# A change to a kernel

A Trainium2 kernel in raw Bass. Each change is traced through the code before it is run; then its result is given, and at the end why.

## The inputs

The reference program's inputs, by name, type and shape:

~~~text
x: float32 [16, 224, 512]
ctx_1024: float32 [16, 750, 512]
L0_xattn_Wq: float32 [512, 512]
L0_xattn_bq: float32 [512]
L0_xattn_Wk: float32 [512, 512]
L0_xattn_bk: float32 [512]
L0_xattn_Wv: float32 [512, 512]
L0_xattn_bv: float32 [512]
L0_xattn_Wo: float32 [512, 512]
L0_xattn_bo: float32 [512]
L0_ffn_w_gate: float32 [1408, 512]
L0_ffn_w_up: float32 [1408, 512]
L0_ffn_w_down: float32 [512, 1408]
~~~

## The kernel

This version passes the check below. Parts that the changes do not touch are left out, as marked.

~~~python
import concourse.bass as bass
from concourse import mybir
from contextlib import ExitStack
F32 = mybir.dt.float32
F32R = mybir.dt.float32r
U32 = mybir.dt.uint32
ALU = mybir.AluOpType
ACT = mybir.ActivationFunctionType
AX = mybir.AxisListType
P = 128
D = 512
KC = D // P
DK = 32
HG = P // DK
NG = D // P
SQ = 224
QH = SQ // 2
SK = 750
KT = 6
KW = SK // KT
SKP = (KT - 1) * KW + P + 1
KSPLIT = (0, 376, SK)
SHIFT = 3 * DK
STK = SHIFT + HG
F = 1408
FC = F // P
CH = (0, 512, 1024, F)
BLK = 16
WU = 2 * FC + FC
EPS = 1e-5
PASSES = ((0, 0), (0, 1), (1, 0))
EXP_MASK = 0x7F800000
SIGN_MASK = 0x80000000
KEEP_MASK = 0xFFE00000
TIE = 2.25 - 2.0 ** -22
QSTEPS = 11
def reached(engine, sem, count):
    if not isinstance(count, int) or count > 0:
        engine.wait_ge(sem, count)
FFN_SLOTS = (0, 1, 3)
PLACES = {
    "max": (0.3, 0.31, 1.3, 2.3, 2.31, 3.3, 4.3, 4.31, 5.3, 6.3, 6.31, 7.3, 8.3, 8.31, 9.3, 10.3),
    "shift": (7.4, 11.4), "pv": (5.1, 9.1), "pv_last": 1.1,
    "sum": 8.1, "inverse": (8.2, 8.25), "heads": 8.28, "heads_hi": 9.2, "sum_lo": 10.2,
    "k": (4.8, 5.8), "k_lo": (5.85, 6.85), "q": 6.8, "q_lo": 7.8, "v": (8.8, 10.8, 11.8),
    "out": (2.6, 3.6), "ctx": (0.6, 1.6, 2.6, 3.6), "xt": (2.7, 3.7), "xt_lo": (3.75, 4.75),
    "norm": (5.6, 6.6), "norm2": (8.6, 9.6), "load": 2.6, "load_res": 6.6, "add_bias": 11.9,
    "ffn_quant": (3.5, 4.5, 4.51, 5.5, 6.5, 7.5, 8.5, 9.5, 10.5, 11.5, 11.51), "ffn_store": 11.6,
}
SLOT_PLACES = (
# ... lines 51 to 155 left out
def slot_units(g, first, last):
    at = PLACES | SLOT_PLACES[g]
    placed = [(float(i), ("score", g, i // 4, i % 4)) for i in range(12)]
    def add(where, *units):
        places = where if isinstance(where, tuple) else (where,)
        placed.extend(zip(places, units))
    ahead = not (last and g == NG - 1)
    if ahead:
        add(0.1, ("stack_low", g + 1))
        add(0.12, ("stack", g + 1))
        add(at["max"], *[("max", g + 1, n) for n in range(16)])
        add(at["shift"], *[("shift", g + 1, n) for n in range(2)])
    add(at["pv"], ("pv", g, 0), ("pv", g, 1))
    if not (first and g == 0):
        add(at["pv_last"], ("pv", g - 1, 2))
        add(at["inverse"], ("inverse", g - 1, 0), ("inverse", g - 1, 1))
        add(at["heads"], ("heads", g - 1))
# ... lines 173 to 202 left out
def batch_units(first, last):
    return [u for g in range(NG) for u in slot_units(g, first, last)]
def start_units():
    units = [("load_x", 0), ("load_w", 0), ("load_ctx", 0), ("load_w", 1), ("load_w", 2), ("load_w", 3)]
    units += [("norm", 0, 0), ("norm", 0, 1), ("norm2", 0, 0), ("norm2", 0, 1)]
    units += [("split_w", 0)] + [("ctx", 0, c) for c in range(KC)] + [("split_w", 1), ("need_w", 0)]
    units += [("k", 0, 0), ("xt", 0, 0), ("k_lo", 0, 0), ("xt_lo", 0, 0), ("xt", 0, 1), ("k", 0, 1)]
    units += [("xt_lo", 0, 1), ("need_w", 1), ("k_lo", 0, 1), ("q", 0), ("mask_q", 0), ("q_lo", 0)]
    units += [("stack_low", 0), ("stack", 0), ("split_w", 2)]
    m = [("max", 0, n) for n in range(16)]
    v = [("v", 0, 0, n) for n in range(KT)]
    units += m[0:2] + [("k", 1, 0)] + m[2:4] + [("k", 1, 1)] + m[4:5] + [("k_lo", 1, 0)] + m[5:6]
    units += [("q", 1), ("mask_q", 1), ("k_lo", 1, 1)] + m[6:8] + [("q_lo", 1), ("split_w", 3), ("need_w", 3)]
    units += v[0:1] + m[8:10] + v[1:2] + [("shift", 0, 0)] + m[10:12] + v[2:3] + m[12:14] + v[3:4] + m[14:15]
    return units + v[4:5] + m[15:16] + v[5:6] + [("shift", 0, 1)]
END_UNITS = [("pv", 3, 2), ("inverse", 3, 0), ("inverse", 3, 1), ("heads", 3), ("heads_hi", 3), ("sum_lo", 3), ("out", 0, 0), ("out", 0, 1)]
def attention(nc, ctx, dram, ident, ln_consts, x1, ffn_raw, ffn_quant, batches):
    def sb(name, shape, dt=F32):
        return ctx.enter_context(nc.sbuf_tensor(name, shape, dt))
    def bank(name):
        return ctx.enter_context(nc.psum_tensor(name, [P, 512], F32))
    def sem(name):
        return ctx.enter_context(nc.semaphore(name))
    w_hi_lo = [[sb(f"w{n}_{h}", [P, KC, D], F32R) for h in ("hi", "lo")] for n in ("k", "q", "v", "o")]
    W_K, W_Q, W_V, W_O = range(4)
    kstack = [sb(f"kstack{i}", [STK, HG, SKP], F32R) for i in range(2)]
    ctx_hi = sb("ctx_hi", [P, KC, SKP], F32R)
    ctx_lo = sb("ctx_lo", [P, KC, SKP], F32R)
    ones = sb("ones", [P, DK])
    biases = sb("biases", [P, 3, KC])
    bo_rows = sb("bo_rows", [QH, D])
    ctx_raw = sb("ctx_raw", [P, KC, SK])
    ctx_part = (ctx_hi, ctx_lo)
    qstack = [sb(f"qstack{i}", [STK, HG, SQ], F32R) for i in range(2)]
    k_low = sb("k_low", [P, SK], F32R)
    k_part = [[sb(f"k_high{i}", [P, SK], F32R), k_low] for i in range(2)]
    q_masked = [sb(f"q_masked{i}", [P, HG, SQ], F32R) for i in range(2)]
    q_part = [[sb(f"q_part{i}{h}", [P, SQ], F32R) for h in range(2)] for i in range(2)]
# ... lines 241 to 267 left out
    made = {n: sem(f"{n}_made") for n in names}
    exp_done = sem("exp_done")
    hi_done = {n: sem(f"{n}_hi_done") for n in ("k", "q", "xt", "ctx", "sum")}
# ... lines 271 to 279 left out
    pow_steps = sem("ln_pow_steps")
# ... lines 281 to 284 left out
    x_loaded = sem("x_loaded")
    res_loaded = sem("res_loaded")
    x1_stored = sem("x1_stored")
    stacked = [sem(f"stacked{i}") for i in range(2)]
    low_stacked = sem("low_stacked")
    neg_zeroed = sem("neg_max_zeroed")
    mask_zeroed = sem("q_mask_zeroed")
    masked = [sem(f"q_masked{i}") for i in range(2)]
    fw_loaded = sem("fw_share_loaded")
    small_loaded = sem("small_loaded")
    w_loaded = [sem(f"w_loaded{n}") for n in range(4)]
    w_hi_done = sem("w_hi_done")
    w_lo_done = sem("w_lo_done")
    consts_made = sem("consts_made")
    ident_made = sem("ident_made")
    pads_zeroed = sem("pads_zeroed")
    ones_stacked = sem("ones_stacked")
    fw_steps = sem("fw_quant_steps")
    fw_stored = sem("fw_share_stored")
    STACK_DMAS = 5 * HG
    def index_of(unit, b):
        kind = unit[0]
        if kind == "v":
            return ((b + unit[1]) * 2 + unit[2]) * KT + unit[3]
        per = {"score": 12, "max": 16, "shift": 2, "k": 2, "q": 1, "pv": 3, "sum": 1}
        if kind in per:
            place = unit[2] * 4 + unit[3] if kind == "score" else unit[2] if len(unit) > 2 else 0
            return (b * NG + unit[1]) * per[kind] + place
        return (b + unit[1]) * {"xt": 2, "out": 2, "ctx": KC}[kind] + unit[2]
    def count(b, *unit):
        return index_of(unit, b) + 1
    def stack_count(b, t):
        return (b * (NG // 2) + t // 2 + 1) * 16 * STACK_DMAS
    def mask_count(b, t):
        return (b * (NG // 2) + t // 2 + 1) * 16 * HG
    def low_count(b, t):
        return (b * NG + t + 1) * 16 * HG
    def freed(engine, unit, b):
        kind = unit[0]
        done = {"k": lo_done["k"], "q": lo_done["q"], "xt": lo_done["xt"], "v": v_copied, "out": x1_done,
                "max": max_reduced, "shift": shift_copied}[kind]
        reached(engine, done, count(b, *unit))
    def phases(engine, body):
        body(0, start_units(), [None, None], [None, None])
        v_end = [("v", 0, 0, KT - 2), ("v", 0, 0, KT - 1)]
        m_end = [("max", 0, 15), ("shift", 0, 1)]
        body(0, batch_units(True, False), list(v_end), list(m_end))
        with engine.Fori(1, batches - 1) as b:
            body(b, batch_units(False, False), list(v_end), list(m_end))
        v_last = [("v", 0, 1, KT - 2), ("v", 0, 1, KT - 1)]
        body(batches - 1, batch_units(False, True), list(v_end), list(m_end))
        body(batches - 1, END_UNITS, v_last, [None, None])
    block = ctx.enter_context(nc.Block())
    @block.tensor
    def _(pe):
        def body(b, units, proj_last, max_last):
            proj = mx = 0
            for u in units:
# ... lines 343 to 355 left out
                if kind == "k":
# ... lines 357 to 361 left out
                    for c in range(KC):
                        for ws, cs in PASSES:
                            last = nc.tensor.matmul(out[:, 0:hi - lo], w_hi_lo[W_K][ws][:, c, g * P:(g + 1) * P],
                                                    ctx_part[cs][:, c, lo:hi], start=(n == 0), stop=(n == 11))
                            n += 1
                    last.then_inc(made["k"], 1)
                elif kind == "q":
                    g = t % NG
# ... lines 370 to 372 left out
                    for c in range(KC):
                        for ws, cs in PASSES:
                            last = nc.tensor.matmul(out[:, 0:SQ], w_hi_lo[W_Q][ws][:, c, g * P:(g + 1) * P],
                                                    xt_part[cs][:, c, :], start=(n == 0), stop=(n == 11))
                            n += 1
                    last.then_inc(made["q"], 1)
                elif kind == "v":
                    half, kt = u[2], u[3]
                    n = 0
                    for c in range(KC):
                        for cs, ws in PASSES:
# ... lines 384 to 386 left out
                            n += 1
                    last.then_inc(made["v"], 1)
                elif kind == "xt":
                    reached(pe, xn_done, 2 * (b + t) + u[2] + 1)
                    for c in range(KC):
                        last = nc.tensor.transpose(out[:, c * QH:(c + 1) * QH], xn[:, u[2], c * P:(c + 1) * P],
                                                   ident[0:QH, 0:QH])
                    last.then_inc(made["xt"], 1)
                elif kind == "out":
                    reached(pe, lo_done["sum"], count(b, "sum", NG * t + 3))
                    n = 0
                    for g in range(NG):
                        for os_, ws in PASSES:
                            last = nc.tensor.matmul(out[0:QH, :], o_part[os_][:, g, u[2] * QH:(u[2] + 1) * QH],
                                                    w_hi_lo[W_O][ws][:, g, :], start=(n == 0), stop=(n == 11))
                            n += 1
                    last.then_inc(made["out"], 1)
                elif kind == "max":
                    half, j, kh = u[2] // 8, u[2] % 8 // 2, u[2] % 2
                    if u[2] == 0:
                        reached(pe, hi_done["k"], count(b, "k", t, 1))
                        reached(pe, masked[t % 2], mask_count(b, t))
                    lo, hi = KSPLIT[kh], KSPLIT[kh + 1]
                    nc.tensor.matmul(out[0:QH, 0:hi - lo], q_masked[t % 2][:, j, half * QH:(half + 1) * QH],
                                     k_part[t % 2][0][:, lo:hi], start=True, stop=True).then_inc(made["max"], 1)
                elif kind == "shift":
                    reached(pe, max_negated, count(b, "shift", t, u[2]))
                    nc.tensor.transpose(out[:, 0:QH], neg_max[:, u[2], :],
                                        ident[0:QH, 0:QH]).then_inc(made["shift"], 1)
                elif kind == "score":
                    p, j = u[2], u[3]
                    if p == 0 and j == 0:
                        reached(pe, stacked[t % 2], stack_count(b, t))
                        reached(pe, low_stacked, low_count(b, t))
                        reached(pe, shift_copied, count(b, "shift", t, 1))
                    reached(pe, exp_done, count(b, "score", t, p, j) - 2)
                    for k in range(2):
                        kt = 2 * p + k
                        last = nc.tensor.matmul(score_bank[j % 2][:, k * SQ:(k + 1) * SQ],
                                                kstack[t % 2][0:STK, j, kt * KW:kt * KW + P],
                                                qstack[t % 2][:, j, :], start=True, stop=True)
                    last.then_inc(made["score"], 1)
                elif kind == "pv":
                    p = u[2]
# ... lines 431 to 435 left out
                    for k in range(2):
# ... lines 437 to 443 left out
                        for j in range(HG):
                            last = nc.tensor.matmul(pv_bank[t % 2][j * DK:(j + 1) * DK, SQ:2 * SQ], ones[0:KW, :],
                                                    probs[p][:, j, k, :], start=False, stop=(kt == KT - 1),
                                                    skip_group_check=True)
                    last.then_inc(made["pv"], 1)
                elif kind == "need_w":
                    pe.wait_ge(w_lo_done, t + 1)
# ... lines 451 to 456 left out
    def _(act):
        def body(b, units, proj_last, max_last):
            proj = mx = 0
            for u in units:
# ... lines 461 to 467 left out
                if kind == "score":
                    p, j = u[2], u[3]
                    act.wait_ge(made["score"], count(b, *u))
                    if j == 0:
                        reached(act, made["pv"], count(b, "pv", t - 1, p))
                    nc.scalar.activation(probs[p][:, j, :, :], score_bank[j % 2][0:KW, 0:2 * SQ].rearrange(
                        "p (k q) -> p k q", k=2), ACT.Exp, scale=float(DK) ** -0.5).then_inc(exp_done, 1)
                elif kind == "k":
                    lo, hi = KSPLIT[u[2]], KSPLIT[u[2] + 1]
                    act.wait_ge(made["k"], count(b, *u))
                    if u[2] == 0:
                        reached(act, stacked[t % 2], stack_count(b, t - 2))
                        reached(act, made["max"], count(b, "max", t - 2, 15))
                    nc.scalar.activation(k_part[t % 2][0][:, lo:hi], src[:, 0:hi - lo], ACT.Identity,
                                         bias=biases[:, 1, t % NG:t % NG + 1]).then_inc(hi_done["k"], 1)
                elif kind == "q":
                    act.wait_ge(made["q"], count(b, *u))
                    nc.scalar.activation(q_part[t % 2][0][:, :], src[:, 0:SQ], ACT.Identity,
                                         bias=biases[:, 0, t % NG:t % NG + 1]).then_inc(hi_done["q"], 1)
                elif kind == "v":
                    act.wait_ge(made["v"], count(b, *u))
                    if u[3] % 3 == 0:
                        reached(act, made["pv"], count(b, "pv", NG * (t - 1) + 2 * u[2] + 1, 2))
                    nc.scalar.activation(values[:, u[2], u[3], :], src[0:KW, 0:256], ACT.Copy).then_inc(v_copied, 1)
                elif kind == "xt":
                    act.wait_ge(made["xt"], count(b, *u))
                    reached(act, made["q"], count(b, "q", NG * t - 1))
                    nc.scalar.activation(xt_part[0][:, :, u[2] * QH:(u[2] + 1) * QH],
                                         src[:, 0:KC * QH].rearrange("p (c q) -> p c q", c=KC),
                                         ACT.Copy).then_inc(hi_done["xt"], 1)
                elif kind == "ctx":
                    reached(act, ctx_loaded, 16 * (b + t + 1))
# ... lines 500 to 502 left out
                    nc.scalar.activation(ctx_hi[:, u[2], 0:SK], ctx_raw[:, u[2], :], ACT.Copy)\
                        .then_inc(hi_done["ctx"], 1)
                elif kind == "shift":
                    act.wait_ge(made["shift"], count(b, *u))
                    row = mbank[SHIFT:STK, 0:QH].unsqueeze(1).to_broadcast([HG, HG, QH])
                    nc.scalar.activation(qstack[t % 2][SHIFT:STK, :, u[2] * QH:(u[2] + 1) * QH], row,
                                         ACT.Copy).then_inc(shift_copied, 1)
                elif kind == "heads_hi":
                    reached(act, normalized, count(b, "sum", t))
                    if t % NG == 0:
                        reached(act, made["out"], count(b, "out", t // NG - 1, 1))
                    nc.scalar.activation(o_part[0][:, t % NG, :], heads[:, :], ACT.Identity,
                                         bias=biases[:, 2, t % NG:t % NG + 1]).then_inc(hi_done["sum"], 1)
                elif kind == "split_w":
                    act.wait_ge(w_loaded[t], 16)
# ... lines 518 to 522 left out
        for par in range(2):
            nc.scalar.activation(kstack[par][SHIFT:STK, :, :], ident[SHIFT:STK, SHIFT:STK].unsqueeze(2).to_broadcast(
                [HG, HG, SKP]), ACT.Copy).then_inc(ones_stacked, 1)
        act.wait_ge(small_loaded, 64)
        phases(act, body)
    @block.vector
    def _(dve):
        def body(b, units, proj_last, max_last):
            proj = mx = 0
            where = {}
            for u in units:
# ... lines 534 to 540 left out
                if kind == "max":
                    half, j, kh = u[2] // 8, u[2] % 8 // 2, u[2] % 2
                    dve.wait_ge(made["max"], count(b, *u))
                    nc.vector.tensor_reduce(row_max[:, half, j, kh:kh + 1], mbank[0:QH, 0:KSPLIT[kh + 1] - KSPLIT[kh]],
                                            AX.X, ALU.max).then_inc(max_reduced, 1)
                    if u[2] % 8 == 7:
                        dve.wait_ge(max_reduced, count(b, *u))
# ... lines 548 to 550 left out
                elif kind == "k_lo":
                    k = ("k", t, u[2])
                    lo, hi = KSPLIT[u[2]], KSPLIT[u[2] + 1]
                    dve.wait_ge(hi_done["k"], count(b, *k))
                    if u[2] == 0:
                        reached(dve, stacked[t % 2], stack_count(b, t - 2))
# ... lines 557 to 561 left out
                elif kind == "q_lo":
                    dve.wait_ge(hi_done["q"], count(b, "q", t))
                    nc.vector.scalar_tensor_tensor(q_part[t % 2][1][:, :], where[("q", t)][:, 0:SQ],
                                                   biases[:, 0, t % NG:t % NG + 1],
                                                   q_part[t % 2][0][:, :].bitcast(F32), ALU.add,
                                                   ALU.subtract).then_inc(lo_done["q"], 1)
                elif kind == "xt_lo":
                    k = ("xt", t, u[2])
                    dve.wait_ge(hi_done["xt"], count(b, *k))
                    part = slice(u[2] * QH, (u[2] + 1) * QH)
                    nc.vector.tensor_tensor(xt_part[1][:, :, part],
# ... lines 573 to 575 left out
                elif kind == "ctx":
                    dve.wait_ge(hi_done["ctx"], count(b, *u))
                    nc.vector.tensor_tensor(ctx_lo[:, u[2], 0:SK], ctx_raw[:, u[2], :],
                                            ctx_hi[:, u[2], 0:SK].bitcast(F32), ALU.subtract)\
# ... lines 580 to 585 left out
                elif kind == "heads":
                    dve.wait_ge(inverted, 2 * count(b, "sum", t))
                    nc.vector.tensor_tensor(heads[:, :], pv_bank[t % 2][:, 0:SQ], heads[:, :],
                                            ALU.mult).then_inc(normalized, 1)
                elif kind == "sum_lo":
                    dve.wait_ge(hi_done["sum"], count(b, "sum", t))
                    nc.vector.scalar_tensor_tensor(o_part[1][:, t % NG, :], heads[:, :],
                                                   biases[:, 2, t % NG:t % NG + 1],
# ... lines 594 to 610 left out
                elif kind == "norm2":
                    n = 2 * (b + t) + u[2]
                    dve.wait_ge(pow_steps, 2 * n + 2)
                    nc.vector.tensor_scalar(xn[:, u[2], :], xn[:, u[2], :], mean_var[:, u[2], 0:1],
                                            rstd[:, u[2]:u[2] + 1], ALU.subtract, ALU.mult).then_inc(xn_done, 1)
                elif kind == "out":
                    dve.wait_ge(made["out"], count(b, *u))
                    reached(dve, bias_added, 2 * (b + t) + u[2] + 1)
                    nc.vector.tensor_tensor(res[:, u[2], :], where[u][0:QH, :], res[:, u[2], :],
                                            ALU.add).then_inc(x1_done, 1)
                elif kind == "split_w":
                    dve.wait_ge(w_hi_done, t + 1)
                    nc.vector.tensor_tensor(w_hi_lo[t][1][:, :, :], w_raw[t],
                                            w_hi_lo[t][0][:, :, :].bitcast(F32), ALU.subtract).then_inc(w_lo_done, 1)
        nc.vector.memset(neg_max[:, :, :], 0.0).then_inc(neg_zeroed, 1)
        nc.vector.memset(ones[:, :], 1.0).then_inc(consts_made, 1)
        nc.vector.memset(ln_consts[:, 0:1], -0.5).then_inc(consts_made, 1)
        nc.vector.memset(ln_consts[:, 1:2], EPS).then_inc(consts_made, 1)
        dve.wait_ge(small_loaded, 64)
        dve.wait_ge(neg_zeroed, 1)
        phases(dve, body)
    @block.gpsimd
    def _(pool):
        def body(b, units, proj_last, max_last):
            for u in units:
                kind, t = u[0], u[1]
                if kind == "norm":
                    n = 2 * (b + t) + u[2]
                    pool.wait_ge(var_done, n + 1)
                    nc.gpsimd.tensor_tensor(rstd[:, u[2]:u[2] + 1], mean_var[:, u[2], 1:2], ln_consts[0:QH, 1:2],
                                            ALU.add).then_inc(pow_steps, 1)
                    pool.wait_ge(pow_steps, 2 * n + 1)
                    nc.gpsimd.tensor_tensor(rstd[:, u[2]:u[2] + 1], rstd[:, u[2]:u[2] + 1], ln_consts[0:QH, 0:1],
                                            ALU.pow).then_inc(pow_steps, 1)
                elif kind == "add_bias":
                    reached(pool, res_loaded, 16 * (b + t + 1))
                    for h in range(2):
                        nc.gpsimd.tensor_tensor(res[:, h, :], res[:, h, :], bo_rows[:, :], ALU.add)\
                            .then_inc(bias_added, 1)
        nc.gpsimd.memset(ident[:, :], 0.0).then_inc(ident_made, 1)
        for par in range(2):
            nc.gpsimd.memset(kstack[par][0:SHIFT, :, SK:SKP].bitcast(F32), 0.0).then_inc(pads_zeroed, 1)
        for par in range(2):
            nc.gpsimd.memset(q_masked[par][:, :, :].bitcast(F32), 0.0).then_inc(mask_zeroed, 1)
        for part in ctx_part:
            nc.gpsimd.memset(part[:, :, SK:SKP].bitcast(F32), 0.0).then_inc(pads_zeroed, 1)
        pool.wait_ge(ident_made, 1)
        nc.gpsimd.affine_select(out=ident[:, :], in_=ident[:, :], compare_op=ALU.not_equal, fill=1.0,
                                base=0, pattern=[[-1, P]], channel_multiplier=1).then_inc(ident_made, 1)
        pool.wait_ge(consts_made, 3)
        pool.wait_ge(small_loaded, 64)
        phases(pool, body)
    @block.sync
    def _(sp):
        def share_of(weights, m, b):
            return weights[m].rearrange("r c -> (r c)").rearrange("(p b k) -> b p k", p=P, k=share)[
                bass.ds(b, 1), :, :].rearrange("b p k -> (b p) k")
        heads_of = [slice(j * DK, (j + 1) * DK) for j in range(HG)]
        def rows(tensor, b, h=None):
            view = tensor.rearrange("b (h p) d -> b p h d", h=2)
            if h is None:
                return view[bass.ds(b, 1), :, :, :].rearrange("b p h d -> (b p) h d")
            return view[bass.ds(b, 1), :, h, :].rearrange("b p d -> (b p) d")
        def body(b, units, proj_last, max_last):
            for u in units:
# ... lines 676 to 699 left out
                elif kind == "load_res":
                    reached(sp, x1_stored, 32 * (b + t))
                    sp.dma_start(res[:, :, :], rows(dram["x"], b + t)).then_inc(res_loaded, 16)
                elif kind == "out":
                    reached(sp, x1_done, count(b, *u))
                    sp.dma_start(rows(x1, b + t, u[2]), res[:, u[2], :]).then_inc(x1_stored, 16)
                elif kind == "mask_q":
                    sp.wait_ge(hi_done["q"], count(b, "q", t))
                    reached(sp, made["max"], count(b, "max", t - 2, 15))
                    for j in range(HG):
                        sp.dma_start(q_masked[t % 2][heads_of[j], j, :].bitcast(F32),
                                     q_part[t % 2][0][heads_of[j], :].bitcast(F32)).then_inc(masked[t % 2], 16)
                elif kind == "stack_low":
                    par = t % 2
                    reached(sp, lo_done["q"], count(b, "q", t))
                    reached(sp, made["score"], count(b, "score", t - 2, 2, 3))
                    for j in range(HG):
                        sp.dma_start(kstack[par][2 * DK:3 * DK, j, 0:SK].bitcast(F32), k_low[heads_of[j], :].bitcast(F32))\
                            .then_inc(low_stacked, 16)
                elif kind == "stack":
                    par = t % 2
                    for j in range(HG):
                        for r in range(2):
                            sp.dma_start(kstack[par][heads_of[r], j, 0:SK].bitcast(F32),
                                         k_part[par][0][heads_of[j], :].bitcast(F32)).then_inc(stacked[par], 16)
                        for r, qp in enumerate((0, 1, 0)):
                            sp.dma_start(qstack[par][heads_of[r], j, :].bitcast(F32),
                                         q_part[par][qp][heads_of[j], :].bitcast(F32)).then_inc(stacked[par], 16)
        sp.wait_ge(mask_zeroed, 2)
        phases(sp, body)
        sp.wait_ge(x1_stored, 32 * batches)
        sp.wait_ge(fw_stored, 48 * batches)
def quantize_step(nc, n, x, a, out, work, scales):
    width = x.shape[1]
    nb = width // BLK
    amax, scale, inv = (s[:, 0:nb] for s in scales)
    power, t = (w[:, 0:width] for w in work)
    def blocks(ap):
        return ap.rearrange("p (n k) -> p n k", k=BLK)
    def spread(ap):
        return ap.unsqueeze(2).to_broadcast([P, nb, BLK])
# ... lines 741 to 763 left out
def feed_forward_weights(nc, ctx, ffn_quant, ffn, ident):
    raw = [[ctx.enter_context(nc.sbuf_tensor(f"fw_raw{r}{n}", [P, D], F32)) for n in range(3)] for r in range(2)]
    banks = [ctx.enter_context(nc.psum_tensor(f"fw_bank{n}", [P, D], F32)) for n in range(3)]
    loaded = [[ctx.enter_context(nc.semaphore(f"fw_loaded{r}{n}")) for n in range(3)] for r in range(2)]
    turned = ctx.enter_context(nc.semaphore("fw_turned"))
    hi_done = ctx.enter_context(nc.semaphore("fw_hi_done"))
    lo_done = ctx.enter_context(nc.semaphore("fw_lo_done"))
    block = ctx.enter_context(nc.Block())
    def place(n, part, i):
        if n == 2:
            return ffn[2][part][:, bass.ds(i, 1), :].rearrange("p a (m n) -> p (a m) n", m=KC)
        return ffn[n][part][:, :, bass.ds(i * P, P)]
    def trips(engine, body):
        body(0, 0, 0)
        with engine.Fori(0, FC // 2) as i:
            body(2 * i + 1, 1, i)
            body(2 * i + 2, 0, i + 1)
    @block.sync
    def _(sp):
        views = [ffn_quant[0].rearrange("(i p) k -> i p k", p=P), ffn_quant[1].rearrange("(i p) k -> i p k", p=P),
                 ffn_quant[2].rearrange("(m p) (j k) -> j p m k", p=P, k=P)]
        def body(i, r, earlier):
            for n in range(3):
                reached(sp, turned, 3 * i - 5 + n)
                if n == 2:
                    sp.dma_start(raw[r][2][:, :].rearrange("p (m k) -> p m k", k=P),
                                 views[2][bass.ds(i, 1), :, :, :].rearrange("a p m k -> (a p) m k"))\
                        .then_inc(loaded[r][n], 16)
                else:
                    sp.dma_start(raw[r][n][:, :], views[n][bass.ds(i, 1), :, :].rearrange("a p k -> (a p) k"))\
                        .then_inc(loaded[r][n], 16)
        body(0, 0, 0)
        body(1, 1, 0)
        body(2, 0, 1)
        with sp.Fori(1, FC // 2) as i:
            body(2 * i + 1, 1, i)
            body(2 * i + 2, 0, i + 1)
    @block.tensor
    def _(pe):
        def body(i, r, earlier):
            for n in range(3):
                unit = 3 * i + n
                pe.wait_ge(loaded[r][n], 16 * earlier + 16)
                reached(pe, lo_done, unit - 2)
                for c in range(KC):
                    last = nc.tensor.transpose(banks[n][:, c * P:(c + 1) * P], raw[r][n][:, c * P:(c + 1) * P],
                                               ident[:, :])
                last.then_inc(turned, 1)
        trips(pe, body)
    @block.scalar
    def _(act):
        def body(i, r, earlier):
            for n in range(3):
                act.wait_ge(turned, 3 * i + n + 1)
                nc.scalar.activation(place(n, 0, i), banks[n][:, :].rearrange("p (c k) -> p c k", c=KC),
                                     ACT.Copy).then_inc(hi_done, 1)
        trips(act, body)
    @block.vector
    def _(dve):
        def body(i, r, earlier):
            for n in range(3):
                dve.wait_ge(hi_done, 3 * i + n + 1)
                nc.vector.tensor_tensor(place(n, 1, i), banks[n][:, :].rearrange("p (c k) -> p c k", c=KC),
                                        place(n, 0, i).bitcast(F32), ALU.subtract).then_inc(lo_done, 1)
        trips(dve, body)
def period_units(n, first=None, left=None):
    def has(k):
        return (first is None or first + k >= 0) and (left is None or k < left)
    def quant(*steps):
        return [("quant", n, s, has(-1), has(2)) for s in steps if has(-1) or has(2)]
    def when(k, *units):
        return list(units) if has(k) else []
# ... lines 836 to 845 left out
def ffn_start_units():
    def quant(n):
        return [("quant", n, s, False, True) for s in range(1, QSTEPS + 1)]
    return [("load", 0), ("load", 1), ("norm", 0), ("normalize", 0), *quant(-2), ("turn_x", 0), ("load", 2),
            ("norm", 1), ("normalize", 1), *quant(-1), ("turn_x_lo", 0), ("norm", 2), ("normalize", 2)]
def feed_forward(nc, ctx, x1, out, ffn, ident, ln_consts, tiles):
    def sb(name, shape, dt=F32):
        return ctx.enter_context(nc.sbuf_tensor(name, shape, dt))
    def bank(name):
        return ctx.enter_context(nc.psum_tensor(name, [P, 512], F32))
    def sem(name):
        return ctx.enter_context(nc.semaphore(name))
    W = F + D
# ... lines 859 to 894 left out
    def phases(engine, body):
        body(0, ffn_start_units())
        for n in range(3):
            body(0, period_units(n, first=n))
        with engine.Fori(1, tiles // 2 - 2) as i:
            body(i, period_units(1) + period_units(2))
        for n in range(1, 6):
            body(tiles // 2 - 2, period_units(n, left=4 - n))
        body(tiles // 2 - 2, [("store", 3)])
    def quant_count(tile, step):
        return QSTEPS * tile + step
    def chunk(c):
        return slice(CH[c], CH[c + 1])
    def by_chunk(ap):
        return ap.rearrange("p (m k) -> p m k", k=P)
    block = ctx.enter_context(nc.Block())
    @block.sync
    def _(sp):
        xs = x1.rearrange("b s d -> (b s) d").rearrange("(n p) d -> n p d", p=P)
        ys = out.rearrange("b s d -> (b s) d").rearrange("(n p) d -> n p d", p=P)
        def body(i, units):
            for kind, n, *_rest in units:
                tile = 2 * i + n
                if kind == "load":
                    reached(sp, x_normed, tile - 1)
                    sp.dma_start(xn[n % 2][:, :], xs[bass.ds(tile, 1), :, :].rearrange("a p d -> (a p) d"))\
                        .then_inc(x_loaded[n % 2], 16)
                elif kind == "load_res":
                    reached(sp, stored[n % 2], 16 * (i + n // 2))
                    sp.dma_start(res[n % 2][:, :], xs[bass.ds(tile, 1), :, :].rearrange("a p d -> (a p) d"))\
                        .then_inc(res_loaded[n % 2], 16)
                elif kind == "store":
                    reached(sp, y_done, tile + 1)
                    sp.dma_start(ys[bass.ds(tile, 1), :, :].rearrange("a p d -> (a p) d"), res[n % 2][:, :])\
                        .then_inc(stored[n % 2], 16)
        phases(sp, body)
        for par in range(2):
            sp.wait_ge(stored[par], 16 * (tiles // 2))
    @block.tensor
    def _(pe):
        def body(i, units):
            for kind, n, *rest in units:
                tile = 2 * i + n
                if kind == "turn_x":
                    reached(pe, q_steps, quant_count(tile, QSTEPS))
                    reached(pe, x_lo, tile)
                    reached(pe, h_lo, 3 * (tile - 4) + 2)
                    for c in range(KC):
                        col = F + c * P
                        last = nc.tensor.transpose(turn_bank[0][:, c * P:(c + 1) * P], quantized[:, col:col + P],
                                                   ident[:, :])
                    last.then_inc(x_turned, 1)
                elif kind == "gate_up":
                    c = rest[0]
                    q = 3 * tile + c
                    par = (3 * n + c) % 2
                    w = CH[c + 1] - CH[c]
                    reached(pe, x_lo, tile + 1)
                    reached(pe, hidden_done, q - 1)
                    for m, banks in ((0, gate_bank), (1, up_bank)):
                        k = 0
                        for kc in range(KC):
                            for xs_, ws in PASSES:
                                last = nc.tensor.matmul(banks[par][:, 0:w], xqt[n % 2][xs_][:, kc, :],
                                                        ffn[m][ws][:, kc, chunk(c)], start=(k == 0), stop=(k == 11))
                                k += 1
                    last.then_inc(gated, 1)
                elif kind == "turn_h":
                    c, after_x = rest
                    q = 3 * tile + c
                    reached(pe, q_steps, quant_count(tile + 3, QSTEPS))
                    reached(pe, h_lo, q - 1 if c else q)
                    if c == 1 and after_x:
                        reached(pe, x_lo, tile + 4)
                    for m in range(CH[c] // P, CH[c + 1] // P):
                        col = m * P - CH[c]
                        last = nc.tensor.transpose(turn_bank[1 - c % 2][:, col:col + P],
                                                   quantized[:, m * P:(m + 1) * P], ident[:, :])
                    last.then_inc(h_turned, 1)
                elif kind == "down":
                    c = rest[0]
                    q = 3 * tile + c
                    reached(pe, h_lo, q + 1)
                    if c == 0:
                        reached(pe, y_done, tile)
                    for m in range(CH[c] // P, CH[c + 1] // P):
                        for k, (hs, ws) in enumerate(PASSES):
                            last = nc.tensor.matmul(down_bank[n % 2][:, :], hqt[hs][:, m, :], ffn[2][ws][:, m, :],
                                                    start=(m == 0 and k == 0), stop=(m == FC - 1 and k == 2))
                    last.then_inc(down_part, 1)
        phases(pe, body)
    @block.scalar
    def _(act):
        def body(i, units):
            for kind, n, *rest in units:
                tile = 2 * i + n
                if kind == "turn_x":
                    act.wait_ge(x_turned, tile + 1)
                    nc.scalar.activation(xqt[n % 2][0][:, :, :], by_chunk(turn_bank[0][:, :]),
                                         ACT.Copy).then_inc(x_hi, 1)
                elif kind == "gate_up":
                    c = rest[0]
                    q = 3 * tile + c
                    par = (3 * n + c) % 2
                    w = CH[c + 1] - CH[c]
                    act.wait_ge(gated, q + 1)
                    reached(act, hidden_done, q - 1)
                    nc.scalar.activation(act_gate[par][:, 0:w], gate_bank[par][:, 0:w],
                                         ACT.Silu).then_inc(silu_done, 1)
                elif kind == "turn_h":
                    c = rest[0]
                    q = 3 * tile + c
                    w = CH[c + 1] - CH[c]
                    act.wait_ge(h_turned, q + 1)
                    reached(act, down_part, q - 2)
                    nc.scalar.activation(hqt[0][:, CH[c] // P:CH[c + 1] // P, :],
                                         by_chunk(turn_bank[1 - c % 2][:, 0:w]), ACT.Copy).then_inc(h_hi, 1)
        phases(act, body)
    @block.gpsimd
    def _(pool):
        def body(i, units):
            for kind, n, *_rest in units:
                tile = 2 * i + n
                if kind == "norm":
                    pool.wait_ge(ln_steps, 2 * tile + 2)
                    nc.gpsimd.tensor_tensor(rstd[:, :], mean_var[:, 1:2], ln_consts[:, 1:2],
                                            ALU.add).then_inc(pow_steps, 1)
                    pool.wait_ge(pow_steps, 2 * tile + 1)
                    nc.gpsimd.tensor_tensor(rstd[:, :], rstd[:, :], ln_consts[:, 0:1],
                                            ALU.pow).then_inc(pow_steps, 1)
        phases(pool, body)
    @block.vector
    def _(dve):
        def body(i, units):
            for kind, n, *rest in units:
                tile = 2 * i + n
                if kind == "norm":
                    dve.wait_ge(x_loaded[n % 2], 16 * (i + n // 2) + 16)
                    nc.vector.bn_stats(stats[:, :], xn[n % 2][:, :]).then_inc(ln_steps, 1)
                    dve.wait_ge(ln_steps, 2 * tile + 1)
                    nc.vector.memset(spacer[:, :], 0.0)
                    nc.vector.bn_aggr(mean_var[:, :], stats[:, :]).then_inc(ln_steps, 1)
                elif kind == "normalize":
                    dve.wait_ge(pow_steps, 2 * tile + 2)
                    nc.vector.tensor_scalar(hidden[:, F:W], xn[n % 2][:, :], mean_var[:, 0:1], rstd[:, :],
                                            ALU.subtract, ALU.mult).then_inc(x_normed, 1)
                elif kind == "quant":
                    step, with_h, with_x = rest
                    if step > 1:
                        dve.wait_ge(q_steps, quant_count(tile + 2, step - 1))
                    else:
                        if with_x:
                            reached(dve, x_normed, tile + 3)
                        if with_h:
                            reached(dve, hidden_done, 3 * tile)
                    if step == QSTEPS and with_x:
                        reached(dve, x_turned, tile + 2)
                    if step == QSTEPS and with_h:
                        reached(dve, h_turned, 3 * (tile - 1))
                    cols = slice(0 if with_h else F, W if with_x else F)
                    blks = slice(cols.start // BLK, cols.stop // BLK)
                    quantize_step(nc, step, hidden[:, cols], scaled[:, cols], quantized[:, cols],
                                  [w[:, cols] for w in work], [s[:, blks] for s in scales]).then_inc(q_steps, 1)
                elif kind == "turn_x_lo":
                    dve.wait_ge(x_hi, tile + 1)
                    nc.vector.tensor_tensor(xqt[n % 2][1][:, :, :], by_chunk(turn_bank[0][:, :]),
                                            xqt[n % 2][0][:, :, :].bitcast(F32), ALU.subtract).then_inc(x_lo, 1)
                elif kind == "hidden":
                    c = rest[0]
                    par = (3 * n + c) % 2
                    w = CH[c + 1] - CH[c]
                    dve.wait_ge(silu_done, 3 * tile + c + 1)
                    if c == 0:
                        dve.wait_ge(q_steps, quant_count(tile + 2, 4))
                    nc.vector.tensor_tensor(hidden[:, chunk(c)], act_gate[par][:, 0:w], up_bank[par][:, 0:w],
                                            ALU.mult).then_inc(hidden_done, 1)
                elif kind == "turn_h_lo":
                    c = rest[0]
                    w = CH[c + 1] - CH[c]
                    part = slice(CH[c] // P, CH[c + 1] // P)
                    dve.wait_ge(h_hi, 3 * tile + c + 1)
                    nc.vector.tensor_tensor(hqt[1][:, part, :], by_chunk(turn_bank[1 - c % 2][:, 0:w]),
                                            hqt[0][:, part, :].bitcast(F32), ALU.subtract).then_inc(h_lo, 1)
                elif kind == "store":
                    dve.wait_ge(down_part, 3 * tile + 3)
                    dve.wait_ge(res_loaded[n % 2], 16 * (i + n // 2) + 16)
                    nc.vector.tensor_tensor(res[n % 2][:, :], down_bank[n % 2][:, :], res[n % 2][:, :],
                                            ALU.add).then_inc(y_done, 1)
        phases(dve, body)
def cross_attention_ffn(nc, dram, out):
    batches = dram["x"].shape[0]
    x1 = nc.dram_tensor("x1_scratch", (batches, SQ, D), F32, kind="Internal").ap()
    ffn_raw = [dram[n] for n in ("gate", "up", "down")]
    ffn_quant = [nc.dram_tensor(f"ffn_quant{n}", w.shape, F32, kind="Internal").ap() for n, w in enumerate(ffn_raw)]
    with ExitStack() as whole:
        def keep(name, shape, dt=F32):
            return whole.enter_context(nc.sbuf_tensor(name, shape, dt))
# ... lines 1092 to 1101 left out
def kernel(x, ctx_1024, L0_xattn_Wq, L0_xattn_bq, L0_xattn_Wk, L0_xattn_bk, L0_xattn_Wv, L0_xattn_bv,
# ... lines 1103 to 1108 left out
    def turned(w):
        return np.ascontiguousarray(np.asarray(w).T.reshape(KC, P, D).transpose(1, 0, 2))
    def columns(b):
        return np.ascontiguousarray(np.asarray(b).reshape(KC, P).T)
# ... lines 1113 to 1121 left out
    dram = {n: nc.dram_tensor(f"in_{n}", a.shape, mybir.dt.from_np(a.dtype), kind="ExternalInput").ap()
            for n, a in arrays.items()}
    out = nc.dram_tensor("out_0", x.shape, F32, kind="ExternalOutput").ap()
# ... lines 1125 to 1128 left out
~~~

## The check

Each version is built for the chip and then run in the instruction-level simulator with its race detector on. The run must end, and the outputs must be finite and agree with the reference within bounds. A version can fail by a data race, a semaphore race, a deadlock, NaN or inf, wrong values, a read of memory that it has not written, or a refusal by the build. The simulator fills memory that was never written with NaN and refuses most reads of bytes that still belong to an earlier tile.

## Change 1, to the kernel above

~~~diff
--- before.py
+++ after.py
@@ -38,6 +38,7 @@
     if not isinstance(count, int) or count > 0:
         engine.wait_ge(sem, count)
 FFN_SLOTS = (0, 1, 3)
+STACK_Q = (1.5, 3.5, 5.5, 7.5)
 PLACES = {
     "max": (0.3, 0.31, 1.3, 2.3, 2.31, 3.3, 4.3, 4.31, 5.3, 6.3, 6.31, 7.3, 8.3, 8.31, 9.3, 10.3),
     "shift": (7.4, 11.4), "pv": (5.1, 9.1), "pv_last": 1.1,
@@ -163,6 +164,7 @@
     if ahead:
         add(0.1, ("stack_low", g + 1))
         add(0.12, ("stack", g + 1))
+        add(STACK_Q, *[("stack_q", g + 1, j) for j in range(HG)])
         add(at["max"], *[("max", g + 1, n) for n in range(16)])
         add(at["shift"], *[("shift", g + 1, n) for n in range(2)])
     add(at["pv"], ("pv", g, 0), ("pv", g, 1))
@@ -208,7 +210,7 @@
     units += [("split_w", 0)] + [("ctx", 0, c) for c in range(KC)] + [("split_w", 1), ("need_w", 0)]
     units += [("k", 0, 0), ("xt", 0, 0), ("k_lo", 0, 0), ("xt_lo", 0, 0), ("xt", 0, 1), ("k", 0, 1)]
     units += [("xt_lo", 0, 1), ("need_w", 1), ("k_lo", 0, 1), ("q", 0), ("mask_q", 0), ("q_lo", 0)]
-    units += [("stack_low", 0), ("stack", 0), ("split_w", 2)]
+    units += [("stack_low", 0), ("stack", 0)] + [("stack_q", 0, j) for j in range(HG)] + [("split_w", 2)]
     m = [("max", 0, n) for n in range(16)]
     v = [("v", 0, 0, n) for n in range(KT)]
     units += m[0:2] + [("k", 1, 0)] + m[2:4] + [("k", 1, 1)] + m[4:5] + [("k_lo", 1, 0)] + m[5:6]
@@ -229,6 +231,7 @@
     ctx_hi = sb("ctx_hi", [P, KC, SKP], F32R)
     ctx_lo = sb("ctx_lo", [P, KC, SKP], F32R)
     ones = sb("ones", [P, DK])
+    head_mask = sb("head_mask", [P, HG])
     biases = sb("biases", [P, 3, KC])
     bo_rows = sb("bo_rows", [QH, D])
     ctx_raw = sb("ctx_raw", [P, KC, SK])
@@ -288,8 +291,9 @@
     stacked = [sem(f"stacked{i}") for i in range(2)]
     low_stacked = sem("low_stacked")
     neg_zeroed = sem("neg_max_zeroed")
-    mask_zeroed = sem("q_mask_zeroed")
-    masked = [sem(f"q_masked{i}") for i in range(2)]
+    head_mask_made = sem("head_mask_made")
+    masked = sem("q_masked")
+    q_stacked = [sem(f"q_high_stacked{i}") for i in range(2)]
     fw_loaded = sem("fw_share_loaded")
     small_loaded = sem("small_loaded")
     w_loaded = [sem(f"w_loaded{n}") for n in range(4)]
@@ -301,7 +305,8 @@
     ones_stacked = sem("ones_stacked")
     fw_steps = sem("fw_quant_steps")
     fw_stored = sem("fw_share_stored")
-    STACK_DMAS = 5 * HG
+    heads_of = [slice(j * DK, (j + 1) * DK) for j in range(HG)]
+    STACK_DMAS = 3 * HG
     def index_of(unit, b):
         kind = unit[0]
         if kind == "v":
@@ -315,8 +320,8 @@
         return index_of(unit, b) + 1
     def stack_count(b, t):
         return (b * (NG // 2) + t // 2 + 1) * 16 * STACK_DMAS
-    def mask_count(b, t):
-        return (b * (NG // 2) + t // 2 + 1) * 16 * HG
+    def q_stack_count(b, t):
+        return (b * (NG // 2) + t // 2 + 1) * 16 * 2 * HG
     def low_count(b, t):
         return (b * NG + t + 1) * 16 * HG
     def freed(engine, unit, b):
@@ -405,7 +410,7 @@
                     half, j, kh = u[2] // 8, u[2] % 8 // 2, u[2] % 2
                     if u[2] == 0:
                         reached(pe, hi_done["k"], count(b, "k", t, 1))
-                        reached(pe, masked[t % 2], mask_count(b, t))
+                        reached(pe, masked, count(b, "q", t))
                     lo, hi = KSPLIT[kh], KSPLIT[kh + 1]
                     nc.tensor.matmul(out[0:QH, 0:hi - lo], q_masked[t % 2][:, j, half * QH:(half + 1) * QH],
                                      k_part[t % 2][0][:, lo:hi], start=True, stop=True).then_inc(made["max"], 1)
@@ -417,6 +422,7 @@
                     p, j = u[2], u[3]
                     if p == 0 and j == 0:
                         reached(pe, stacked[t % 2], stack_count(b, t))
+                        reached(pe, q_stacked[t % 2], q_stack_count(b, t))
                         reached(pe, low_stacked, low_count(b, t))
                         reached(pe, shift_copied, count(b, "shift", t, 1))
                     reached(pe, exp_done, count(b, "score", t, p, j) - 2)
@@ -482,6 +488,7 @@
                                          bias=biases[:, 1, t % NG:t % NG + 1]).then_inc(hi_done["k"], 1)
                 elif kind == "q":
                     act.wait_ge(made["q"], count(b, *u))
+                    reached(act, q_stacked[t % 2], q_stack_count(b, t - 2))
                     nc.scalar.activation(q_part[t % 2][0][:, :], src[:, 0:SQ], ACT.Identity,
                                          bias=biases[:, 0, t % NG:t % NG + 1]).then_inc(hi_done["q"], 1)
                 elif kind == "v":
@@ -507,6 +514,15 @@
                     row = mbank[SHIFT:STK, 0:QH].unsqueeze(1).to_broadcast([HG, HG, QH])
                     nc.scalar.activation(qstack[t % 2][SHIFT:STK, :, u[2] * QH:(u[2] + 1) * QH], row,
                                          ACT.Copy).then_inc(shift_copied, 1)
+                elif kind == "stack_q":
+                    par = t % 2
+                    if u[2] == 0:
+                        act.wait_ge(hi_done["q"], count(b, "q", t))
+                        reached(act, made["score"], count(b, "score", t - 2, 2, 3))
+                    j = u[2]
+                    for r in (0, 2):
+                        act.dma_start(qstack[par][heads_of[r], j, :].bitcast(F32),
+                                      q_part[par][0][heads_of[j], :].bitcast(F32)).then_inc(q_stacked[par], 16)
                 elif kind == "heads_hi":
                     reached(act, normalized, count(b, "sum", t))
                     if t % NG == 0:
@@ -622,6 +638,10 @@
                     dve.wait_ge(w_hi_done, t + 1)
                     nc.vector.tensor_tensor(w_hi_lo[t][1][:, :, :], w_raw[t],
                                             w_hi_lo[t][0][:, :, :].bitcast(F32), ALU.subtract).then_inc(w_lo_done, 1)
+        nc.vector.memset(head_mask[:, :], 0.0).then_inc(head_mask_made, 1)
+        dve.wait_ge(head_mask_made, 1)
+        for j in range(HG):
+            nc.vector.memset(head_mask[j * DK:(j + 1) * DK, j:j + 1], 1.0).then_inc(head_mask_made, 1)
         nc.vector.memset(neg_max[:, :, :], 0.0).then_inc(neg_zeroed, 1)
         nc.vector.memset(ones[:, :], 1.0).then_inc(consts_made, 1)
         nc.vector.memset(ln_consts[:, 0:1], -0.5).then_inc(consts_made, 1)
@@ -642,6 +662,13 @@
                     pool.wait_ge(pow_steps, 2 * n + 1)
                     nc.gpsimd.tensor_tensor(rstd[:, u[2]:u[2] + 1], rstd[:, u[2]:u[2] + 1], ln_consts[0:QH, 0:1],
                                             ALU.pow).then_inc(pow_steps, 1)
+                elif kind == "mask_q":
+                    pool.wait_ge(hi_done["q"], count(b, "q", t))
+                    reached(pool, made["max"], count(b, "max", t - 2, 15))
+                    nc.gpsimd.tensor_tensor(q_masked[t % 2][:, :, :],
+                                            q_part[t % 2][0][:, :].unsqueeze(1).to_broadcast([P, HG, SQ]),
+                                            head_mask[:, :].unsqueeze(2).to_broadcast([P, HG, SQ]), ALU.mult)\
+                        .then_inc(masked, 1)
                 elif kind == "add_bias":
                     reached(pool, res_loaded, 16 * (b + t + 1))
                     for h in range(2):
@@ -650,8 +677,6 @@
         nc.gpsimd.memset(ident[:, :], 0.0).then_inc(ident_made, 1)
         for par in range(2):
             nc.gpsimd.memset(kstack[par][0:SHIFT, :, SK:SKP].bitcast(F32), 0.0).then_inc(pads_zeroed, 1)
-        for par in range(2):
-            nc.gpsimd.memset(q_masked[par][:, :, :].bitcast(F32), 0.0).then_inc(mask_zeroed, 1)
         for part in ctx_part:
             nc.gpsimd.memset(part[:, :, SK:SKP].bitcast(F32), 0.0).then_inc(pads_zeroed, 1)
         pool.wait_ge(ident_made, 1)
@@ -659,13 +684,13 @@
                                 base=0, pattern=[[-1, P]], channel_multiplier=1).then_inc(ident_made, 1)
         pool.wait_ge(consts_made, 3)
         pool.wait_ge(small_loaded, 64)
+        pool.wait_ge(head_mask_made, 1 + HG)
         phases(pool, body)
     @block.sync
     def _(sp):
         def share_of(weights, m, b):
             return weights[m].rearrange("r c -> (r c)").rearrange("(p b k) -> b p k", p=P, k=share)[
                 bass.ds(b, 1), :, :].rearrange("b p k -> (b p) k")
-        heads_of = [slice(j * DK, (j + 1) * DK) for j in range(HG)]
         def rows(tensor, b, h=None):
             view = tensor.rearrange("b (h p) d -> b p h d", h=2)
             if h is None:
@@ -703,12 +728,6 @@
                 elif kind == "out":
                     reached(sp, x1_done, count(b, *u))
                     sp.dma_start(rows(x1, b + t, u[2]), res[:, u[2], :]).then_inc(x1_stored, 16)
-                elif kind == "mask_q":
-                    sp.wait_ge(hi_done["q"], count(b, "q", t))
-                    reached(sp, made["max"], count(b, "max", t - 2, 15))
-                    for j in range(HG):
-                        sp.dma_start(q_masked[t % 2][heads_of[j], j, :].bitcast(F32),
-                                     q_part[t % 2][0][heads_of[j], :].bitcast(F32)).then_inc(masked[t % 2], 16)
                 elif kind == "stack_low":
                     par = t % 2
                     reached(sp, lo_done["q"], count(b, "q", t))
@@ -722,10 +741,8 @@
                         for r in range(2):
                             sp.dma_start(kstack[par][heads_of[r], j, 0:SK].bitcast(F32),
                                          k_part[par][0][heads_of[j], :].bitcast(F32)).then_inc(stacked[par], 16)
-                        for r, qp in enumerate((0, 1, 0)):
-                            sp.dma_start(qstack[par][heads_of[r], j, :].bitcast(F32),
-                                         q_part[par][qp][heads_of[j], :].bitcast(F32)).then_inc(stacked[par], 16)
-        sp.wait_ge(mask_zeroed, 2)
+                        sp.dma_start(qstack[par][heads_of[1], j, :].bitcast(F32),
+                                     q_part[par][1][heads_of[j], :].bitcast(F32)).then_inc(stacked[par], 16)
         phases(sp, body)
         sp.wait_ge(x1_stored, 32 * batches)
         sp.wait_ge(fw_stored, 48 * batches)
~~~

### Trace

1. The hunks in order.
   - `STACK_Q` is new. `slot_units` and `start_units` gain units `("stack_q", t, j)`.
   - `head_mask` [128, 4] F32 is new.
   - Semaphores: `mask_zeroed` goes and `head_mask_made` comes. `masked` becomes one semaphore, and `q_stacked[2]` is new.
   - `heads_of` moves outward. `STACK_DMAS` goes from 20 to 12, and `q_stack_count` replaces `mask_count`.
   - PE: max waits on the new `masked`, and score adds a wait on `q_stacked`.
   - ACT: "q" waits for `q_stacked` of t-2. "stack_q" issues two DMAs per head into `qstack` rows 0:32 and 64:96.
   - DVE: five memsets of `head_mask`.
   - Pool: "mask_q" becomes a multiply into `q_masked`. The `q_masked` memsets go, and a wait for `head_mask_made` at 5 is added.
   - SP: "mask_q", the wait on `mask_zeroed`, and the high q copies in "stack" go.

2. DMA totals. SP "stack" issues, per head, two kstack copies and one qstack copy into `heads_of[1]`: 3 x 4 = 12, so 192 per tile. `stack_count(0,0)` = 1 x 16 x 12 = 192, which agrees. "stack_q" issues 2 x 4 = 8 DMAs, 128 in all, and `q_stack_count(0,0)` = 128. At t=1 it is again 128, on the other semaphore. At b=1, t=4 it is (2+2+1) x 128 = 640. Parity-0 tiles so far are two in batch 0, two in batch 1 and the next batch's first, five in all, so it agrees.

3. Row coverage of `qstack`. Rows 0:32 held part 0, 32:64 part 1 and 64:96 part 0. ACT now writes `for r in (0, 2)` from `q_part[par][0]`, and SP writes r=1 from `q_part[par][1]`. Rows 96:100 stay with "shift". All 100 rows are written, by disjoint writers.

4. Can PE score read `qstack` early? At p=0, j=0 it waits on `stacked`, the new `q_stacked`, `low_stacked` and `shift_copied`. The Trainium skill's DMA page says that only the full increment means all data landed, and that DMAs sharing a semaphore can fill one another's count. Both points are met if t+2's DMAs are not in flight during a wait for t. "stack_q" of t+2 follows ACT's "q" of t+2, which waits `q_stack_count(b, t - 2)` for its own unit, that is, the total for tile t. It also waits `made["score"]` of (t,2,3), which PE makes only after its own wait. All eight of a tile's DMAs belong to one total. Closed.

5. Overwrite of `qstack`. "stack_q" at j=0 waits `made["score"]`, `count(b, "score", t - 2, 2, 3)`. For t=2, b=0 that is 0 x 12 + 11 + 1 = 12, the last score of tile 0. For t=1, b=0 it is -12 + 12 = 0 and is skipped. For j=1 to 3, ACT is past that wait already. SP's row-1 copy still follows the same wait in "stack_low".

6. Overwrite of `q_part[par][0]` by ACT "q" of t+2. Its readers at tile t are:
   - the ACT DMAs, closed by the new `q_stacked` wait;
   - DVE "q_lo": `lo_done["q"]` is awaited by SP "stack_low" before "stack", and ACT "k" of t+2 waits for `stacked`, ahead of q of t+2;
   - the Pool multiply: PE max (t,0) waits `masked` at `count(b,"q",t)`. PE does this in slot t-1, before it makes q of t+2, and ACT waits on `made["q"]`.

   All three are ordered. `q_part[par][1]` is still read only by SP "stack" and by no moved access; `k_lo` on DVE waits `stacked` of t-2 before the later `q_lo`.

7. `masked` as a single count. Pool adds 1 per tile in order, and `count(b,"q",t)` = 4b + t + 1: 1 for tile 0, 2 for tile 1, 5 for b=1, t=0. Could tile t+1's increment stand in for tile t's? One in-order producer makes them; Pool's cores can drift, but the completion increment needs all eight cores. The count is right.

8. Overwrite of `q_masked`. Pool waits `made["max"]` of (t-2, 15): -16+16 = 0 for t=1, skipped, and 16 for t=2. The multiply writes all [128, 4, 224] elements, so the removed zero memsets leave nothing unwritten. Off-head elements are q x 0 = 0. The on-head element is q x 1, unchanged.

9. `head_mask`. The zero memset gives 1, DVE waits for 1, and four memsets at partitions 0, 32, 64 and 96, columns 0 to 3, bring it to 5. Pool waits `1 + HG` = 5 before any unit. DVE waits on nothing from Pool before these memsets, so this cannot block.

10. Is the Pool multiply legal? Output and inputs are in SBUF, and GpSimd does elementwise work. The output is F32R as in the DVE subtractions, and the operands are [128,4,224] with stride-0 broadcasts. `in0` is F32R without a bitcast, while the DVE reads of such tiles use `.bitcast(F32)`. Would the build refuse that, or the write of F32R from Pool? The Trainium skill does not say. Nothing printed forbids it, so it stays a residual risk. The DMAs bitcast both sides to F32, so no cast is asked of the ACT queue, which is hardware DGE.

11. Deadlock. In slot g, ACT meets "stack_q" (g+1,0) at 1.5. It needs score (g-1,2,3), from slot g-1, and `hi_done["q"]` of g+1, also from slot g-1. The fourth, at 7.5, precedes the scores of g+1. ACT "q" of g+2 waits for DMAs of tile g, issued in slot g-1 or at the start. For q of 0 and 1 the count is ((-2 or -1)//2 + 1) x 128 = 0. In the start list "stack_q" 0 follows "q" 0 and precedes the maxes. Pool "mask_q" (g+2) needs max (g,15) from slot g-1. Its neighbours "norm" and "add_bias" wait on DVE and on SP's load. The exact slots are in left-out lines of `slot_units`, but the printed placement shows no return path.

12. Waits that left with SP's "mask_q" and `mask_zeroed`. `hi_done["q"]` is implied for "stack_low" by `lo_done["q"]`. High k is implied too, since DVE runs `k_lo` after `hi_done["k"]` and before `q_lo`. kstack pads SK:SKP are disjoint from SP's 0:SK. Pool's memsets still precede its first `masked` increment, which PE awaits before any score. Guards of "load_x" and the weight share are left out and not judged.

13. Left-out preambles of the engine bodies decide how "stack_q" picks a bank, if at all; it uses none. `head_mask` adds only 16 bytes per partition, and the semaphores grow by one.

14. Weighing up. No printed line gives a fault. The riskiest new access is ACT's rewrite of `q_part[par][0]` against its own in-flight DMAs, closed by `reached(act, q_stacked[t % 2], q_stack_count(b, t - 2))`. What remains is the F32R operand on Pool and the unseen guards on SP. The forecast is a pass.

Verdict before the run: it passes the check (chance of passing: 80 in 100).

### Result

The version passed the check. It also gave the right result on a Trainium2 chip.

## Why change 1 passed

A near version failed with a data race:

~~~text
RaceCondition: Serialization hazard (Pool instruction with Q7 core 2 reading SBUF partitions 32-47 then Pool instruction with Q7 core 0 reading SBUF partitions 32-47): the earlier instruction is Pool instruction #33 and engine Pool is only synchronized with Pool instructions through #32 when the current instruction issues; two Q7 cores both reading, or both writing, the same 16 SBUF partitions at the same time can corrupt data and hang the Pool engine (seen on trn2 hardware). Make the Pool engine wait for the earlier instruction's completion before it issues the current one.
Earlier instruction:
[cut]
~~~

From that version to this one (the hunks that bear on the fault; 7 others are left out):

~~~diff
--- before.py
+++ after.py
@@ -640,4 +639,8 @@
                     nc.vector.tensor_tensor(w_hi_lo[t][1][:, :, :], w_raw[t],
                                             w_hi_lo[t][0][:, :, :].bitcast(F32), ALU.subtract).then_inc(w_lo_done, 1)
+        nc.vector.memset(head_mask[:, :], 0.0).then_inc(head_mask_made, 1)
+        dve.wait_ge(head_mask_made, 1)
+        for j in range(HG):
+            nc.vector.memset(head_mask[j * DK:(j + 1) * DK, j:j + 1], 1.0).then_inc(head_mask_made, 1)
         nc.vector.memset(neg_max[:, :, :], 0.0).then_inc(neg_zeroed, 1)
         nc.vector.memset(ones[:, :], 1.0).then_inc(consts_made, 1)
@@ -663,7 +666,8 @@
                     pool.wait_ge(hi_done["q"], count(b, "q", t))
                     reached(pool, made["max"], count(b, "max", t - 2, 15))
-                    for j in range(HG):
-                        nc.gpsimd.tensor_copy(q_masked[t % 2][heads_of[j], j, :],
-                                              q_part[t % 2][0][heads_of[j], :]).then_inc(masked[t % 2], 1)
+                    nc.gpsimd.tensor_tensor(q_masked[t % 2][:, :, :],
+                                            q_part[t % 2][0][:, :].unsqueeze(1).to_broadcast([P, HG, SQ]),
+                                            head_mask[:, :].unsqueeze(2).to_broadcast([P, HG, SQ]), ALU.mult)\
+                        .then_inc(masked, 1)
                 elif kind == "add_bias":
                     reached(pool, res_loaded, 16 * (b + t + 1))
~~~

The easiest place to break was Pool's new "mask_q". The near version ran `nc.gpsimd.tensor_copy(q_masked[t % 2][heads_of[j], j, :], q_part[t % 2][0][heads_of[j], :])` once per head, so the operands started at partitions 0, 32, 64 and 96.

In a Pool compute instruction, Q7 cores are counted from an operand's start partition. In the copy that starts at 32, core 0 reads partitions 32-47. In an operand that starts at 0 and reaches past 47, core 2 reads those partitions. That is the pair of cores in the message: the later instruction is the j=1 copy, since no other printed Pool instruction starts at partition 32. The earlier one, #33, is cut from the message; it is likely a wide Pool instruction that starts at 0, such as an `add_bias` or "norm" step on 112 rows. Pool was synchronized only through #32, and consecutive Pool instructions are no barrier between cores, as the Trainium skill's GPSIMD page says.

This version issues one `nc.gpsimd.tensor_tensor(q_masked[t % 2][:, :, :], ...)` over all 128 partitions from start 0. The printed Pool instructions all start at partition 0, so each group of 16 partitions belongs to the same core throughout. The writes at offsets, `head_mask[j * DK:(j + 1) * DK, j:j + 1]`, are DVE memsets, which no Q7 core executes. The zeros of `head_mask` clear the other heads' rows.

The trace in hindsight. The forecast was right. The counts recompute: 192 and 128 DMA increments, 640 for b=1, t=4, `masked` 5 for b=1, t=0, and `head_mask_made` 5. Steps 4 to 8 closed the ordering of the q buffers with printed waits.

The gap is in steps 7 and 10. Step 7 noted that "Pool's cores can drift" but tested only the increment. Neither step compared the start partitions of neighbouring Pool instructions, which is what the near version failed on, so the pass was only partly argued.

The result settles step 10's doubt about an F32R operand on Pool. Step 11 leaned on left-out placement lines of `slot_units`, and step 12 left the guards of "load_x" and the weight share unjudged; the pass shows no fault there.

To carry over. When per-head work on partition slices moves to Pool, compare the start partitions of neighbouring Pool instructions: different starts can give the same 16 partitions to different Q7 cores, which needs a completion wait or an explicit drain, or one instruction that starts at the same partition as the others.
